# A change to a kernel

A Trainium2 kernel in raw Bass. Each change is traced through the code before it is run; then its result is given, and at the end why.

## The inputs

The reference program's inputs, by name, type and shape:

~~~text
x: float32 [4, 128, 512]
ctx_512: float32 [4, 2048, 256]
L0_xattn_Wq: float32 [512, 512]
L0_xattn_bq: float32 [512]
L0_xattn_Wk: float32 [256, 512]
L0_xattn_bk: float32 [512]
L0_xattn_Wv: float32 [256, 512]
L0_xattn_bv: float32 [512]
L0_attn_D: float32 [512]
L0_attn_Lambda_re: float32 [64]
L0_attn_Lambda_im: float32 [64]
L0_attn_log_dt: float32 [512]
L0_attn_W_re: float32 [512, 64]
L0_attn_W_im: float32 [512, 64]
L0_ffn_w_gate: float32 [512, 8]
L0_ffn_b_gate: float32 [8]
L0_ffn_W1: float32 [8, 512, 2048]
L0_ffn_b1: float32 [8, 2048]
L0_ffn_W2: float32 [8, 2048, 512]
L0_ffn_b2: float32 [8, 512]
~~~

## The kernel

This version passes the check below. Parts that the changes do not touch are left out, as marked.

~~~python
from contextlib import ExitStack
import concourse.bass as bass
from concourse import mybir
F32 = mybir.dt.float32
F32R = mybir.dt.float32r
I32 = mybir.dt.int32
U32 = mybir.dt.uint32
ALU = mybir.AluOpType
ACT = mybir.ActivationFunctionType
AX = mybir.AxisListType.X
P = 128
NB, LQ, D = 4, 128, 512
LK, DC = 2048, 256
NS = 64
NE, DM = 8, 2048
DCH, CCH, MCH = D // P, DC // P, DM // P
# ... lines 17 to 21 left out
MAXW = NE + (NB * LQ - NE) // P
HB_CH = 4
# ... lines 24 to 26 left out
BLOCKS = (("h", 0), ("h", 1), ("h", 2), ("o", 0), ("h", 3), ("o", 1), ("o", 2), ("o", 3))
PARTS = 2 * len(BLOCKS)
WHOLE = (6, 14, 15)
HALVED = PARTS - len(WHOLE)
# ... lines 31 to 41 left out
TABLE_COLS = _at
COLS = 148
K1 = 16
S_BANK = [0, 1, 2, 3]
T0, T1, T2, O_BANK = 4, 5, 6, 7
H_BANK, T_BANK, Y_BANK = (4, 5), (6, 7), 0
FILLS = [(S_BANK[d], ("wqk", d)) for d in range(DCH)]
FILLS += [((T0, T1, T2, O_BANK)[b], ("xnT", b)) for b in range(NB)]
FILLS += [(S_BANK[c], ("q", c)) for c in range(CCH)] + [(O_BANK, ("qb", 0))]
FILLS += [(S_BANK[j], ("s", 0, j)) for j in range(NQ)] + [(T0, ("qb", 1))]
for _b in range(NB - 1):
    for _j in range(NQ):
        FILLS += [((T1, T2)[_j % 2], ("pT", _b, _j)), (S_BANK[_j], ("s", _b + 1, _j))]
    FILLS.append((O_BANK, ("pv", _b)))
    if _b:
        FILLS += [(T0, ("anT", _b - 1)), (T0, ("av", _b - 1))]
FILLS += [(T1, ("pT", 3, 0)), (T2, ("pT", 3, 1)), (T0, ("anT", 2)), (T1, ("pT", 3, 2)), (O_BANK, ("pv", 3)),
          (T2, ("pT", 3, 3)), (T0, ("av", 2)), (T0, ("anT", 3)), (T0, ("av", 3))]
FILLS += [((*S_BANK, T1, T2)[_f % 6], ("k1", _f)) for _f in range(K1)]
FILLS += [(T1, ("uc", 0)), (T2, ("us", 0)), (T0, ("k2",)), (S_BANK[2], ("uc", 1)), (S_BANK[3], ("us", 1)),
          (S_BANK[0], ("k3", 0)), (S_BANK[1], ("k3", 1)), (O_BANK, ("uc", 2)), (T0, ("us", 2)), (S_BANK[0], ("y", 0)),
          (T1, ("uc", 3)), (T2, ("us", 3)), (S_BANK[1], ("y", 1)), (S_BANK[2], ("x2T", 0)), (S_BANK[3], ("y", 2)),
          (S_BANK[2], ("lg", 0)), (O_BANK, ("x2T", 1)), (T0, ("y", 3)), (O_BANK, ("lg", 1)), (T1, ("x2T", 2)),
          (T1, ("lg", 2)), (T2, ("x2T", 3)), (T2, ("lg", 3)), (S_BANK[0], ("route",))]
FILLS += [(S_BANK[c], ("xs", c)) for c in range(DCH)]
# ... lines 67 to 71 left out
def perceiver_layer(nc, x, ctx, ctx_turned, wq_t, wkb_t, bkq, wv, bv, log_dt, w_ri, lam, d_skip,
                    w_gate, b_gate, w1, b1, w2, b2, times, tables, out):
    x_rows = x.rearrange("(b t) h -> t b h", t=P)
    sorted_rows = nc.dram_tensor("sorted_rows", ((NB + 1) * P, D + 2), F32, kind="Internal").ap()
    with ExitStack() as stack:
        def sb(name, shape, dt=F32):
            return stack.enter_context(nc.sbuf_tensor(name, shape, dt))
        def sem(name):
            return stack.enter_context(nc.semaphore(name))
        bank = stack.enter_context(nc.psum_tensor("bank", [P, 8, 512], F32))
# ... lines 82 to 85 left out
        x_ext = sb("x_ext", [P, NB, D + 2])
        x_sb = x_ext[:, :, 0:D]
# ... lines 88 to 92 left out
        late = sb("late", [P, 5 * D])
        kfreq = late[:, 0:2 * D].rearrange("p (k h) -> p k h", k=2)
        wri = late[:, 2 * D:4 * D].rearrange("p (k h) -> p k h", k=2)
        dt_sb = late[:, 4 * D:5 * D]
        xs_t = late[:].rearrange("p (c n) -> p c n", c=DCH)
        small = sb("small", [P, 1024])
        tab = sb("tab", [P, TABLE_COLS])
        cols = sb("cols", [P, COLS])
        icols = sb("icols", [P, 24], I32)
        def table(name):
            lo, hi = TABLES[name]
            return tab[:, lo:hi]
# ... lines 105 to 109 left out
        b_tab = ring[:, 7, :].rearrange("p (b h) -> p b h", h=D)
        b_sin1 = ring[:, 6, :].rearrange("p (b h) -> p b h", h=D)
        k_parts = ring[:, 6, :].rearrange("p (b h) -> p b h", h=D)
        b_sin2 = work[:].rearrange("p (b h) -> p b h", h=D)
        xn2 = work[:, 0:2048].rearrange("p (b h) -> p b h", h=D)
        scratch = ring[:, 8:10, :].rearrange("p s n -> p (s n)")
        xn1 = scratch[:, 0:2048].rearrange("p (b h) -> p b h", h=D)
# ... lines 117 to 120 left out
        u_sb = scratch[:, 4096:6144].rearrange("p (b h) -> p b h", h=D)
# ... lines 122 to 132 left out
        wk_at = 4 * D - DCH * (DC + 1)
        wk_sb = late[:, wk_at:4 * D].rearrange("p (e c) -> p e c", e=DCH)
        spectra = [[half[:, i * D:(i + 1) * D] for i in range(4)] for half in (work[:, 2048:4096], probs)]
# ... lines 136 to 138 left out
        round_v = small[:].rearrange("p (a h) -> p a h", h=D)
        by_group = small[:].rearrange("p (g n) -> p g n", n=2 * HG)
        pad_rows = work[:, 0:D + 2]
        k_time = small[:, 0:D]
        b1_sb = small[:, 0:NE * MCH].rearrange("p (e c) -> p e c", e=NE)
        y_out = small[:, 512:1024]
        b2_sb = [work[:, i * D:(i + 1) * D] for i in range(NB2)]
        hid = [work[:, 2048 + i * D:2560 + i * D] for i in range(2)]
        w_hi = nc.alloc_sbuf_tensor_at("w_hi", [P, NSPLIT, 2, 512], F32R, offset=ring_at + NSLOT * 16384)
        w_lo = nc.alloc_sbuf_tensor_at("w_lo", [P, NSPLIT, 2, 512], F32R, offset=ring_at + (NSLOT + 1) * 16384)
        x_hi = nc.alloc_sbuf_tensor_at("x_hi", [P, DCH, P], F32R, offset=work_at + 3072 * 4)
        x_lo = nc.alloc_sbuf_tensor_at("x_lo", [P, DCH, P], F32R, offset=work_at + 3584 * 4)
        h_hi = nc.alloc_sbuf_tensor_at("h_hi", [P, 2, HB_CH, P], F32R, offset=hbuf_at)
        h_lo = nc.alloc_sbuf_tensor_at("h_lo", [P, 2, HB_CH, P], F32R, offset=work_at + 1024 * 4)
        xn2_hi = [w_hi[:, 2 + b // 2, b % 2, :] for b in range(NB)]
        xn2_lo = [w_lo[:, 2 + b // 2, b % 2, :] for b in range(NB)]
        onehot = nc.alloc_sbuf_tensor_at("onehot", [P, NB, D], F32R, offset=work_at)
# ... lines 156 to 173 left out
        logits = tab[:, TABLES["pick"][0]:TABLES["pick"][0] + NB * NE].rearrange("p (b e) -> p b e", e=NE)
        rt0 = TABLES["cos_f"][0]
        def route(i, n):
            return tab[:, rt0 + i:rt0 + i + n]
# ... lines 178 to 184 left out
        prob = x_ext[:, :, D:D + 1].rearrange("p b o -> p (b o)")
        token = x_ext[:, :, D + 1:D + 2].rearrange("p b o -> p (b o)").bitcast(U32)
        rt1 = TABLES["sin_f"][0]
        lexp = tab[:, rt1:rt1 + 32].rearrange("p (b e) -> p b e", e=NE)
        nwin = tab[:, rt1 + 32:rt1 + 40]
        cum9 = tab[:, rt1 + 40:rt1 + 49]
        slot_e = tab[:, rt1 + 57:rt1 + 89].rearrange("p (b e) -> p b e", e=NE)
        slot = tab[:, rt1 + 89:rt1 + 93]
        rt2 = TABLES["cos_t"][0]
        cum_prod = tab[:, rt2:rt2 + 72].rearrange("p (e f) -> p e f", f=NE)
        slot_k = tab[:, rt2 + 72:rt2 + 88].rearrange("p (b k) -> p b k", b=NB)
        off9 = tab[:, rt2 + 88:rt2 + 97]
        rt3 = TABLES["sin_t"][0]
        seq_before = tab[:, rt3:rt3 + (NB + 1) * NE].rearrange("p (b e) -> p b e", e=NE)
        win_i = icols[:, 0:NE + 1]
        off_i = icols[:, 9:17]
# ... lines 201 to 204 left out
        filled = [sem(f"bank{k}_filled") for k in range(8)]
        drained = [sem(f"bank{k}_drained") for k in range(8)]
# ... lines 207 to 215 left out
        half_ready, zeros_ready = sem("half_ready"), sem("zeros_ready")
# ... lines 217 to 228 left out
        windows_ready, rows_ready = sem("windows_ready"), sem("rows_ready")
        onehot_ready, pad_ready = sem("onehot_ready"), sem("pad_ready")
        x_hi_ready, xw_ready = sem("x_hi_ready"), sem("xw_ready")
        parts_used = sem("parts_used")
        hi_ready, lo_ready = sem("hi_ready"), sem("lo_ready")
        h_copied = [sem(f"h{p}_copied") for p in range(2)]
        t_filled = [sem(f"t{p}_filled") for p in range(2)]
        h_relu = [sem(f"h{p}_relu") for p in range(2)]
        h_hi_ready = [sem(f"h{p}_hi_ready") for p in range(2)]
        h_lo_ready = [sem(f"h{p}_lo_ready") for p in range(2)]
# ... lines 239 to 245 left out
        def after_fill(eng, what):
            b, n = FILL_NO[what]
            eng.wait_ge(filled[b], n)
        def after_read(eng, what):
            b, n = FILL_NO[what]
            eng.wait_ge(drained[b], n)
        def may_fill(eng, what):
            b, n = FILL_NO[what]
            if n > 1:
                eng.wait_ge(drained[b], n - 1)
            return bank[:, b, :]
        def did_fill(ins, what):
            ins.then_inc(filled[FILL_NO[what][0]], 1)
        def may_read(eng, what):
            after_fill(eng, what)
            return bank[:, FILL_NO[what][0], :]
        def did_read(ins, what):
            ins.then_inc(drained[FILL_NO[what][0]], 1)
        def sorted_tokens(eng, c, copy):
            src = may_read(eng, ("xs", c))
            did_read(copy(xs_t[:, c, 0:NB * P], src), ("xs", c))
        def window_row(offset, i):
            return nc.s_assert_within(offset + i * P, 0, NB * P,
                                      skip_runtime_bounds_check_because="windows cover only the tokens there are")
        def unit_of(e, n):
            what, i = BLOCKS[n // 2]
            return UNITS * e + (0 if what == "h" else 2) + i // 2
        def weight_part(e, n):
            what, i = BLOCKS[n // 2]
            g = n % 2
            half = ring[:, weight_place(unit_of(e, n)), :]
            if what == "h":
# ... lines 278 to 281 left out
        def wait_block(eng, w, what, i):
            back = i < 0
            n = 2 * BLOCKS.index((what, i % 4)) + 2
            eng.wait_ge(parts_used, PARTS * w + n + (0 if back else PARTS))
        def halved(n):
            return n + 1 - len([m for m in WHOLE if m <= n])
        def block_may_copy(eng, p, w, k):
            wait_block(eng, w, "h", 2 * k + p)
            if p == 0 or k == 1:
                eng.wait_ge(h_lo_ready[p], 2 * w + k + 1 if p == 0 else w + 2)
            before = 2 * k + p - 2
            if not {2 * BLOCKS.index(("o", before % 4)) + g for g in range(2)}.isdisjoint(WHOLE):
# ... lines 294 to 298 left out
        def _(sp):
# ... lines 300 to 303 left out
            sp.dma_start(tab[:], tables).then_inc(tab_loaded, 16)
# ... lines 305 to 342 left out
            sp.wait_ge(windows_ready, 1)
            last = [sp.value_load(win_i[0:1, e + 1:e + 2], min_val=0, max_val=MAXW) for e in range(NE)]
# ... lines 345 to 350 left out
            after_fill(sp, ("xs", DCH - 1))
            for e in range(NB2):
                load_b2(e)
            for j in range(NSLOT, NE * UNITS):
# ... lines 355 to 357 left out
                block = BLOCKS.index(("h" if u < 2 else "o", 2 * (u % 2) + 1))
# ... lines 359 to 364 left out
        def _(act):
# ... lines 366 to 375 left out
            def turns(first, last):
                for i in range(first, last):
# ... lines 378 to 381 left out
                    ins = act.activation(dst, heads(dt_sb), ACT.Identity, scale=step_ph[:, i:i + 1], bias=shift)
# ... lines 383 to 395 left out
            def weights_copy(d):
                src = may_read(act, ("wqk", d))
                act.activation(wqk[:, d, :], src[:, 0:DC], ACT.Identity)
                if d == DCH - 1:
                    act.activation(qbias, src[:, DC + 4:DC + 7], ACT.Identity)
                did_read(act.activation(wqb[:, d:d + 1], src[:, DC:DC + 1], ACT.Identity), ("wqk", d))
            def turned_rows(b):
                src = may_read(act, ("xnT", b))
                did_read(act.activation(xn1_t[:, :, b * P:(b + 1) * P], src.rearrange("p (c n) -> p c n", c=DCH),
                                        ACT.Identity), ("xnT", b))
# ... lines 406 to 411 left out
            after_read(act, ("wqk", DCH - 1))
            src = may_read(act, ("q", 0))
            did_read(act.activation(q_t[:, 0, :], src, ACT.Identity, bias=qbias[:, 0:1]), ("q", 0))
# ... lines 415 to 428 left out
            def turned_gate_rows(b):
                src = may_read(act, ("x2T", b))
                if b > 0:
                    after_fill(act, ("lg", b - 1))
                did_read(act.activation(xn2_t, src.rearrange("p (c n) -> p c n", c=DCH), ACT.Identity), ("x2T", b))
# ... lines 434 to 444 left out
            def b_magnitudes(first, last):
                act.wait_ge(a_mags_used, 3 if first >= 4 else 4)
                for k in range(first, last):
                    if k == 0:
                        act.wait_ge(wri_loaded, 16)
                        act.activation(b_tab[0:NS, 0, :], wri[0:NS, 0, :], ACT.Identity)
                        ins = act.activation(b_tab[NS:P, 0, :], wri[NS:P, 1, :], ACT.Identity, scale=-1.0)
# ... lines 452 to 455 left out
            def turned_probs(b, j):
# ... lines 457 to 459 left out
                did_read(act.activation(probs_t[:, KPQ * j:KPQ * j + KPQ, :],
                                        src.rearrange("p (k n) -> p k n", k=KPQ), ACT.Identity),
# ... lines 462 to 478 left out
            a_magnitudes(6, 7)
            turned_probs(1, 1)
            softmax_exp(1, 3)
            a_magnitudes(7, 10)
            turned_probs(1, 2)
            a_magnitudes(10, 12)
            turned_probs(1, 3)
            b_sines(1)
            softmax_exp(2, 0)
            softmax_exp(2, 1)
            turned_probs(2, 0)
            softmax_exp(2, 2)
            a_magnitudes(12, 13)
            turned_probs(2, 1)
            softmax_exp(2, 3)
            a_magnitudes(13, 16)
            turned_probs(2, 2)
            turned_probs(2, 3)
            b_magnitudes(4, 8)
            for j in range(NQ):
                softmax_exp(3, j)
            b_magnitudes(0, 2)
            turned_probs(3, 0)
            turned_probs(3, 1)
            b_magnitudes(2, 3)
            turned_probs(3, 2)
            turned_probs(3, 3)
            b_magnitudes(3, 4)
            src = may_read(act, ("k3", 1))
            did_read(act.activation(kfreq[:, 1, :], src, ACT.Identity), ("k3", 1))
            def rows_high(b):
                act.wait_ge(xn2_ready, b + 1)
                act.activation(xn2_hi[b], xn2[:, b, :], ACT.Identity).then_inc(xn2_hi_ready, 1)
            for b in range(NB):
                turned_gate_rows(b)
                rows_high(b)
            after_fill(act, ("k3", 1))
            act.dma_start(b1_sb, b1).then_inc(bias_loaded, 16)
# ... lines 517 to 523 stand in the diff
                unit = unit_of(e, n)
                act.wait_ge(place_loaded[weight_place(unit)], 16 * weight_count(unit))
                act.wait_ge(parts_used, PARTS * (w + 1) + n - NSPLIT + 1)
                if n == 2:
                    after_fill(act, ("xs", DCH - 1))
                act.activation(w_hi[:, n % NSPLIT, :, :], weight_part(e, n), ACT.Identity).then_inc(hi_ready, 1)
            def outputs_copy(w):
                act.wait_ge(parts_used, PARTS * w + PARTS)
                act.wait_ge(rows_sent, 16 * w + 16)
                act.wait_ge(sorted_sent, 16 * NB)
                act.wait_ge(x_rows_ready, w + 1)
                act.activation(y_out, bank[:, Y_BANK, :], ACT.Identity, scale=x_rows_w[:, D:D + 1]).then_inc(y_copied, 1)
            def block_copy(w, k):
                block_may_copy(act, 0, w, k)
                act.activation(hid[0], bank[:, H_BANK[0], :], ACT.Identity).then_inc(h_copied[0], 1)
            def block_relu(e, w, k):
                block_may_relu(act, 0, w, k)
                for i in range(HB_CH):
                    m = 2 * HB_CH * k + i
                    ins = act.activation(hid[0][:, i * P:(i + 1) * P], bank[:, T_BANK[0], i * P:(i + 1) * P], ACT.Relu,
                                         bias=b1_sb[:, e, m:m + 1])
                ins.then_inc(h_relu[0], 1)
            def block_high(w, i):
                p, k = i % 2, i // 2
                act.wait_ge(h_relu[p], 2 * w + k + 2)
                wait_block(act, w, "o", i - 2 if p == 0 else i - 4)
                act.activation(h_hi[:, p, :, :], hid[p].rearrange("p (m s) -> p m s", m=HB_CH), ACT.Identity) \
                    .then_inc(h_hi_ready[p], 1)
# ... lines 552 to 560 stand in the diff
                            split_high(e, w, n)
                        block_copy(w, 0)
                        for n in (7,):
                            split_high(e, w, n)
                        block_relu(e, w, 0)
                        block_high(w, 0)
                        for n in range(8, 10):
                            split_high(e, w, n)
                        block_high(w, 1)
                        for n in range(10, 12):
                            split_high(e, w, n)
                        block_copy(w, 1)
                        for n in range(12, 14):
                            split_high(e, w, n)
                        block_relu(e, w, 1)
                        block_high(w, 2)
            outputs_copy(bounds[NE])
        @block.vector
        def _(dve):
            steps = [0]
            def link(ins):
                steps[0] += 1
                ins.then_inc(dve_step, 1)
                dve.wait_ge(dve_step, steps[0])
            dve.memset(m_half, -0.5).then_inc(half_ready, 1)
            dve.memset(quarter, TWO_PI / 4).then_inc(half_ready, 1)
            dve.wait_ge(dt_ready, 2)
            dve.tensor_scalar(step_mag, step_l, decay, -1.0, ALU.mult, ALU.mult).then_inc(step_mag_ready, 1)
            dve.tensor_scalar(step_ph, step_l, lam_c[:, 1:2], 1.0 / TWO_PI, ALU.mult, ALU.mult) \
                .then_inc(step_ph_ready, 1)
            def phases(turns, whole, n, ready):
                dve.wait_ge(turns_ready, n)
                if n > 1:
                    dve.wait_ge(*((a_phase_ready, n - 1) if n <= AH // 2 + 1 else (b_phase_ready, n - AH // 2 - 1)))
                link(dve.tensor_scalar(whole, turns, ROUND, ROUND, ALU.add, ALU.subtract))
                dve.tensor_tensor(turns, whole, turns, ALU.subtract).then_inc(ready, 1)
            def a_phases(i):
                first, last = max(2 * i, 1), 2 * i + 2
# ... lines 599 to 643 left out
            after_read(dve, ("wqk", DCH - 1))
# ... lines 645 to 658 left out
            def a_table(i):
# ... lines 660 to 662 left out
                rows = a_tab[:, :, steps_of(4 * i + first, 4 * i + 4)]
                dve.tensor_tensor(rows, rows, a_mags[i][:, :, steps_of(first, 4)], ALU.mult).then_inc(a_mags_used, 1)
            def fine(i):
                return slice(max(4 * i, 1), 4 * i + 4)
            def b_weighted(i, k):
# ... lines 668 to 670 left out
                return dve.tensor_tensor(sines, sines, wri[:, k, :].unsqueeze(1).to_broadcast([P, sines.shape[1], D]),
                                         ALU.mult)
            def b_sum(i):
                rows = fine(i)
                return dve.tensor_tensor(b_sin1[:, rows, :], b_sin1[:, rows, :], b_sin2[:, rows, :], ALU.add)
            def b_table(i):
                rows = fine(i)
                dve.wait_ge(b_mags_ready, 2 - i)
                dve.tensor_tensor(b_tab[:, rows, :], b_tab[:, rows, :], b_sin1[:, rows, :], ALU.mult) \
# ... lines 680 to 704 left out
            def values_added(b):
                src = may_read(dve, ("av", b))
                did_read(dve.tensor_tensor(x_sb[:, b, :], src, x_sb[:, b, :], ALU.add), ("av", b))
                after_read(dve, ("av", b))
# ... lines 709 to 711 left out
            def freq_reads(b):
# ... lines 713 to 715 left out
                if b == 0:
                    after_read(dve, ("k3", 0))
                    after_read(dve, ("k3", 1))
# ... lines 719 to 722 left out
            def time_reads(b):
                src = may_read(dve, ("y", b))
                did_read(dve.tensor_tensor(x_sb[:, b, :], src, x_sb[:, b, :], ALU.add), ("y", b))
                after_read(dve, ("y", b))
# ... lines 727 to 729 left out
            def gate_reads(b):
                dve.wait_ge(gate_loaded, 32)
                src = may_read(dve, ("lg", b))
                did_read(dve.tensor_tensor(logits[:, b, :], src[:, 0:NE], bg_sb[:], ALU.add), ("lg", b))
# ... lines 734 to 736 left out
            after_read(dve, ("qb", 0))
# ... lines 738 to 750 left out
            after_read(dve, ("qb", 1))
# ... lines 752 to 830 left out
            after_read(dve, ("lg", 3))
# ... lines 832 to 840 left out
            seq_counts = src[:, NB * NE:2 * NB * NE].rearrange("p (b e) -> p b e", e=NE)
            for b in range(NB):
                link(dve.tensor_tensor(seq_before[:, b + 1, :], seq_before[:, b, :], seq_counts[:, b, :], ALU.add))
            counts = seq_before[:, NB, :]
            did_read(dve.tensor_tensor(slot_e, seq_before[:, 0:NB, :], ranks, ALU.add), ("route",))
            before = table("before_e").rearrange("p (e f) -> p e f", f=NE)
            link(dve.tensor_tensor(cum_prod, before, counts.unsqueeze(1).to_broadcast([P, NE + 1, NE]), ALU.mult))
            link(dve.tensor_reduce(off9, cum_prod, AX, ALU.add))
            dve.tensor_scalar(nwin, counts, P / 2 - 0.5, 1.0 / P, ALU.add, ALU.mult)
            after_read(dve, ("route",))
            link(dve.tensor_tensor(slot_e, slot_e, off9[:, 0:NE].unsqueeze(1).to_broadcast([P, NB, NE]), ALU.add))
            link(dve.tensor_tensor(slot_e, slot_e, hot, ALU.mult))
            link(dve.tensor_reduce(slot, slot_e, AX, ALU.add))
            link(dve.tensor_tensor(slot_k, slot.unsqueeze(2).to_broadcast([P, NB, NB]),
                                   table("blocks").unsqueeze(1).to_broadcast([P, NB, NB]), ALU.subtract))
            for b in range(NB):
                dve.tensor_tensor(onehot[:, b, :].rearrange("p (k s) -> p k s", k=NB),
                                  table("iota").unsqueeze(1).to_broadcast([P, NB, P]),
                                  slot_k[:, b, :].unsqueeze(2).to_broadcast([P, NB, P]), ALU.is_equal) \
                    .then_inc(onehot_ready, 1)
            link(dve.tensor_scalar(nwin, nwin, ROUND, None, ALU.add))
            link(dve.tensor_scalar(nwin, nwin, ROUND, None, ALU.subtract))
            link(dve.tensor_tensor(cum_prod, before, nwin.unsqueeze(1).to_broadcast([P, NE + 1, NE]), ALU.mult))
            link(dve.tensor_reduce(cum9, cum_prod, AX, ALU.add))
            dve.tensor_copy(win_i, cum9).then_inc(windows_ready, 1)
            dve.tensor_copy(off_i, off9[:, 0:NE]).then_inc(windows_ready, 1)
            dve.tensor_copy(row_i, slot).then_inc(rows_ready, 1)
            dve.tensor_copy(token, table("token")).then_inc(rows_ready, 1)
            one_ahead = [*h_copied, *t_filled, *h_relu, *h_lo_ready, y_added, x_rows_ready]
            for i, s in enumerate(one_ahead + PARTS * [parts_used]):
                dve.memset(spare[:, i:i + 1], 0.0).then_inc(s, 1)
            dve.wait_ge(lexp_ready, 1)
            link(dve.tensor_reduce(psum_e, lexp, AX, ALU.add))
            dve.reciprocal(prob, psum_e).then_inc(prob_ready, 1)
            dve.memset(xs_t[:, :, NB * P:], 0.0).then_inc(pad_ready, 1)
            dve.wait_ge(windows_ready, 2)
            bounds = [dve.value_load(win_i[0:1, 0:1], min_val=0, max_val=MAXW)]
            bounds.append(dve.value_load(win_i[0:1, 1:2], min_val=0, max_val=MAXW))
# ... lines 879 to 887 stand in the diff
                dve.tensor_copy(hid[1], bank[:, H_BANK[1], :]).then_inc(h_copied[1], 1)
            def block_relu(e, w, k):
                block_may_relu(dve, 1, w, k)
                for i in range(HB_CH):
                    m = HB_CH * (2 * k + 1) + i
                    ins = dve.tensor_scalar(hid[1][:, i * P:(i + 1) * P], bank[:, T_BANK[1], i * P:(i + 1) * P],
                                            b1_sb[:, e, m:m + 1], 0.0, ALU.add, ALU.max)
                ins.then_inc(h_relu[1], 1)
            def block_low(w, i):
                p, k = i % 2, i // 2
                dve.wait_ge(h_hi_ready[p], 2 * w + k + 1 if p == 0 else w + 1)
                dve.tensor_tensor(h_lo[:, p, :, :], hid[p].rearrange("p (m s) -> p m s", m=HB_CH), h_hi[:, p, :, :],
                                  ALU.subtract).then_inc(h_lo_ready[p], 1)
            def low_part(e, w, n):
                dve.wait_ge(hi_ready, HALVED * w + halved(n))
                dve.tensor_tensor(w_lo[:, n % NSPLIT, :, :], weight_part(e, n), w_hi[:, n % NSPLIT, :, :],
                                  ALU.subtract).then_inc(lo_ready, 1)
            def bias_added(e, w):
                dve.wait_ge(x_rows_loaded, 16 * w + 16)
                dve.wait_ge(b2_loaded[e % NB2], 16 * (e // NB2 + 1))
                dve.scalar_tensor_tensor(out=x_rows_w[:, 0:D], in0=b2_sb[e % NB2], scalar=x_rows_w[:, D:D + 1],
                                         in1=x_rows_w[:, 0:D], op0=ALU.mult, op1=ALU.add).then_inc(x_rows_ready, 1)
            for e in range(NE):
                if e > 0:
                    bounds.append(dve.value_load(win_i[0:1, e + 1:e + 2], min_val=0, max_val=MAXW))
                    offset = dve.value_load(off_i[0:1, e:e + 1], min_val=0, max_val=NB * P)
# ... lines 914 to 923 stand in the diff
                        block_relu(e, w, 0)
                        for n in range(8, 10):
                            low_part(e, w, n)
                        block_low(w, 1)
                        for n in range(10, 12):
                            low_part(e, w, n)
                        block_copy(w, 1)
                        for n in range(12, 14):
                            low_part(e, w, n)
                        block_low(w, 2)
                        block_relu(e, w, 1)
                        bias_added(e, w)
        @block.gpsimd
        def _(pool):
            def inverse_root(k):
                tiles = slice(0, NB) if k == 1 else slice((k - 2) % NB, (k - 2) % NB + 1)
                pool.wait_ge(var_ready, k)
                pool.tensor_tensor(rstd[:, tiles], var_eps[:, tiles], m_half[:, tiles], ALU.pow) \
                    .then_inc(rstd_ready, 1)
            pool.memset(pad_rows[:, 0:D + 1], 0.0).then_inc(zeros_ready, 1)
            pool.memset(pad_rows[:, D + 1:D + 2], 1.0).then_inc(zeros_ready, 1)
            pool.wait_ge(zeros_ready, 2)
            for i in range(2):
                rows = slice(i * P // 2, (i + 1) * P // 2)
                pool.dma_start(sorted_rows[NB * P:, :][rows], pad_rows[rows]).then_inc(rows_sent, 16)
            pool.memset(a_tab[0:NS, :, steps_of(0, 1)], 1.0).then_inc(coarse_start, 1)
            pool.memset(a_tab[NS:P, :, steps_of(0, 1)], 0.0).then_inc(coarse_start, 1)
            pool.wait_ge(coarse_start, 2)
# ... lines 952 to 970 stand in the diff
                        pool.wait_ge(x_rows_ready, w + 2)
                        pool.wait_ge(y_copied, w + 2)
                        pool.tensor_tensor(y_out, y_out, x_rows_w[:, 0:D], ALU.add).then_inc(y_added, 1)
                        pool.wait_ge(y_added, w + 2)
                        pool.tensor_tensor(rstd, m_half, m_half, ALU.mult)
                        pool.indirect_dma_start(out, bass.IndirectOffsetOnAxis(ap=x_rows_w[:, D + 1:D + 2].bitcast(U32), axis=0),
                                                y_out, None, bounds_check=NB * LQ - 1, oob_is_err=False) \
                            .then_inc(rows_sent, 16)
            pool.wait_ge(rows_sent, 16 * bounds[NE] + 32)
        @block.tensor
# ... lines 981 to 986 stand in the diff
                for e in range(DCH):
                    ins = pe.matmul(dst[:, 0:DC + 1], wq_sb[:, e, col_slice(d)], wk_sb[:, e, :],
                                    start=e == 0, stop=e == DCH - 1)
                if d == DCH - 1:
                    pe.wait_ge(bkq_loaded, 16)
                    for c in range(CCH):
                        for e in range(DCH):
                            pe.matmul(dst[:, DC + 4 + c:DC + 5 + c], wk_sb[:, e, col_slice(c)], bkq_sb[:, e, 1:2],
                                      start=e == 0, stop=e == DCH - 1)
                    pe.wait_ge(tab_loaded, 16)
                    pe.wait_ge(bkq_ready, 1)
                    ins = pe.matmul(dst[:, DC + 6:DC + 7], ones, bkq_sum, start=True, stop=True)
                did_fill(ins, ("wqk", d))
            for b in range(NB):
                dst = may_fill(pe, ("xnT", b))
                pe.wait_ge(xn1_ready, b + 1)
                for c in range(DCH):
                    ins = pe.transpose(dst[:, col_slice(c)], xn1[:, b, col_slice(c)], ident)
                did_fill(ins, ("xnT", b))
            for d in range(DCH):
                after_read(pe, ("wqk", d))
            for b in range(NB):
                after_read(pe, ("xnT", b))
            for c in range(CCH):
                dst = may_fill(pe, ("q", c))
                for d in range(DCH):
                    ins = pe.matmul(dst, wqk[:, d, col_slice(c)], xn1_t[:, d, :], start=d == 0, stop=d == DCH - 1)
                did_fill(ins, ("q", c))
            def key_bias(k, batches):
                dst = may_fill(pe, ("qb", k))
                for b in batches:
                    for d in range(DCH):
                        ins = pe.matmul(dst[:, b:b + 1], xn1_t[:, d, col_slice(b)], wqb[:, d:d + 1],
                                        start=d == 0, stop=d == DCH - 1)
                did_fill(ins, ("qb", k))
            key_bias(0, (0,))
            def scores(b, j):
                dst = may_fill(pe, ("s", b, j))
                if j == 0:
                    pe.wait_ge(place_loaded[2 * (b % 2)], 16 * (b // 2 + 1))
                for c in range(CCH):
                    if b == 0 and j == 0:
                        after_read(pe, ("q", c))
                    ins = pe.matmul(dst, q_t[:, c, col_slice(b)], ctx_t[b][:, c, 512 * j:512 * (j + 1)],
                                    start=c == 0, stop=c == CCH - 1)
                did_fill(ins, ("s", b, j))
            def turn_probs(b, j):
                after_read(pe, ("s", b, j))
                dst = may_fill(pe, ("pT", b, j))
                for k in range(KPQ):
                    ins = pe.transpose(dst[:, col_slice(k)], probs[:, col_slice(KPQ * j + k)], ident)
                did_fill(ins, ("pT", b, j))
            def probs_context(b, quarters=range(NQ)):
                for j in quarters:
                    if j == 0:
                        may_fill(pe, ("pv", b))
                        pe.wait_ge(place_loaded[2 * (b % 2) + 1], 16 * (b // 2 + 1))
                    dst = bank[:, O_BANK, 0:DC]
                    after_read(pe, ("pT", b, j))
                    for k in range(KPQ * j, KPQ * j + KPQ):
                        ins = pe.matmul(dst, probs_t[:, k, :], ctx_sb[b][:, k, :], start=k == 0, stop=k == KCH - 1)
                    if j == NQ - 1:
                        did_fill(ins, ("pv", b))
            def kernel_products(f):
                dst = may_fill(pe, ("k1", f))
# ... lines 1052 to 1055 left out
                did_fill(ins, ("k1", f))
            def kernel_in_time():
                dst = may_fill(pe, ("k2",))
                pe.wait_ge(d_loaded, 16)
                pe.matmul(dst, ident[0:1, :], d_sb, start=True, stop=False)
                for f in range(K1 - 6, K1):
                    after_read(pe, ("k1", f))
# ... lines 1063 to 1066 left out
                did_fill(ins, ("k2",))
            def kernel_in_frequency():
                after_read(pe, ("k2",))
                for i in range(2):
                    dst = may_fill(pe, ("k3", i))
                    did_fill(pe.matmul(dst, table(("cos_f", "sin_f")[i]), k_time, start=True, stop=True), ("k3", i))
            def turn_values(b):
                dst = may_fill(pe, ("anT", b))
                after_read(pe, ("pv", b))
                for c in range(CCH):
                    ins = pe.transpose(dst[:, col_slice(c)], an[:, col_slice(c)], ident)
                did_fill(ins, ("anT", b))
            def values(b):
                dst = may_fill(pe, ("av", b))
                pe.wait_ge(wv_loaded, 16)
                pe.wait_ge(bv_loaded, 16)
                after_read(pe, ("anT", b))
# ... lines 1084 to 1086 left out
                did_fill(ins, ("av", b))
            def to_frequency(b):
                pe.wait_ge(u_ready, b + 1)
                for what, name in ((("uc", b), "cos_f"), (("us", b), "sin_f")):
                    dst = may_fill(pe, what)
                    did_fill(pe.matmul(dst, table(name), u_sb[:, b, :], start=True, stop=True), what)
            def to_time(b):
                after_read(pe, ("uc", b))
                after_read(pe, ("us", b))
                dst = may_fill(pe, ("y", b))
# ... lines 1097 to 1100 left out
                did_fill(pe.matmul(dst, table("sin_t"), sin2, start=False, stop=True), ("y", b))
            def turn_gate_rows(b):
                pe.wait_ge(xn2_ready, b + 1)
                dst = may_fill(pe, ("x2T", b))
                for c in range(DCH):
                    ins = pe.transpose(dst[:, col_slice(c)], xn2[:, b, col_slice(c)], ident)
                did_fill(ins, ("x2T", b))
            def gate(b):
                dst = may_fill(pe, ("lg", b))
                pe.wait_ge(gate_loaded, 32)
                after_read(pe, ("x2T", b))
                for c in range(DCH):
                    ins = pe.matmul(dst[:, 0:NE], xn2_t[:, c, :], wg_sb[:, c, :], start=c == 0, stop=c == DCH - 1)
                did_fill(ins, ("lg", b))
# ... lines 1115 to 1120 left out
                    scores(b + 1, j)
                    if b and j == 0:
                        turn_values(b - 1)
                    if b and j == 1:
                        values(b - 1)
                probs_context(b)
            turn_probs(3, 0)
            turn_probs(3, 1)
            turn_values(2)
            turn_probs(3, 2)
            probs_context(3, (0,))
            turn_probs(3, 3)
            values(2)
            probs_context(3, (1, 2, 3))
            pe.wait_ge(coarse_start, 2)
            pe.wait_ge(a_mags_used, 4)
            pe.wait_ge(b_tab_ready, 2)
            for f in range(4):
                kernel_products(f)
            turn_values(3)
            for f in range(4, 8):
                kernel_products(f)
            values(3)
            for f in range(8, K1):
                kernel_products(f)
            to_frequency(0)
            kernel_in_time()
            to_frequency(1)
            kernel_in_frequency()
            to_frequency(2)
            to_time(0)
            to_frequency(3)
            to_time(1)
            turn_gate_rows(0)
            to_time(2)
            gate(0)
            turn_gate_rows(1)
            to_time(3)
# ... lines 1159 to 1164 stand in the diff
            pe.wait_ge(hot_ready, 1)
# ... lines 1166 to 1180 stand in the diff
                        unit = unit_of(e, n)
# ... lines 1182 to 1198 stand in the diff
                pe.wait_ge(h_relu[p], 2 * w + k + 1)
                for c in range(HB_CH):
                    ins = pe.transpose(bank[:, T_BANK[p], col_slice(c)], hid[p][:, col_slice(c)], ident)
# ... lines 1202 to 1212 stand in the diff
                pe.wait_ge(drained[b], FILL_COUNT[b])
# ... lines 1214 to 1220 stand in the diff
                        hidden(e, w, 2)
                        turn_hidden(w, 1)
                        pe.wait_ge(y_copied, w + 1)
                        output(e, w, 0)
                        hidden(e, w, 3)
                        turn_hidden(w, 2)
                        output(e, w, 1)
                        turn_hidden(w, 3)
                        output(e, w, 2)
                        output(e, w, 3)
def shape_tables():
    import numpy as np
    t = np.zeros((P, TABLE_COLS), np.float32)
    def put(name, value):
        lo, hi = TABLES[name]
        t[:, lo:hi] = value
    p = np.arange(P)
    angle = np.pi * (((2 * p[None, :] + 1) * p[:, None]) % (4 * P)) / (2 * P)
    put("ident", np.eye(P))
    put("ones", 1.0)
    put("cos_f", np.cos(angle))
    put("sin_f", np.sin(angle))
    put("cos_t", np.cos(angle.T) / P)
    put("sin_t", np.sin(angle.T) / P)
    put("pick", np.arange(P + BL - 1)[None, :] == (BL * (p // HG) + BL - 1)[:, None])
    put("own", np.arange(HG)[None, :] == (p % HG)[:, None])
    put("earlier", p[:, None] < p[None, :])
    put("iota", np.arange(P))
    put("blocks", P * np.arange(NB))
    put("token", P * np.arange(NB)[None, :] + p[:, None])
    put("rank_e", NE - np.arange(NE))
    put("before_e", (np.arange(NE)[None, :] < np.arange(NE + 1)[:, None]).ravel())
    return t
def time_tables():
    import numpy as np
    p = np.arange(P)
    times = np.tile(np.concatenate([BL * np.arange(AH), np.arange(BL)]), (P, 1))
    turns = np.where(p[:, None] < NS, [[0.25, 0.25, 0.5]], [[0.0, 0.5, 0.75]])
    return np.concatenate([times, turns], 1).astype(np.float32)
def kernel(**inputs):
# ... lines 1261 to 1267 left out
    arrays = {
        "x": g["x"].reshape(NB * LQ, D),
# ... lines 1270 to 1279 left out
        "d_skip": g["L0_attn_D"].reshape(1, D),
# ... lines 1281 to 1290 left out
    args = [nc.dram_tensor(k, v.shape, mybir.dt.from_np(v.dtype), kind="ExternalInput").ap()
            for k, v in arrays.items()]
    out = nc.dram_tensor("out", (NB * LQ, D), F32, kind="ExternalOutput").ap()
    perceiver_layer(nc, *args, out)
    r = run_bass_kernel_spmd(nc, [arrays], core_ids=[0])
    return r.results[0]["out"].reshape(NB, LQ, D)
~~~

## The check

Each version is built for the chip and then run in the instruction-level simulator with its race detector on. The run must end, and the outputs must be finite and agree with the reference within bounds. A version can fail by a data race, a semaphore race, a deadlock, NaN or inf, wrong values, a read of memory that it has not written, or a refusal by the build. The simulator fills memory that was never written with NaN and refuses most reads of bytes that still belong to an earlier tile.

## Change 1, to the kernel above

~~~diff
--- before.py
+++ after.py
@@ -517,7 +517,8 @@
             act.wait_ge(lsub_ready, 1)
             act.activation(lexp, lsub, ACT.Exp).then_inc(lexp_ready, 1)
             act.wait_ge(windows_ready, 2)
-            bounds = [act.value_load(win_i[0:1, e:e + 1], min_val=0, max_val=MAXW) for e in range(NE + 1)]
+            bounds = [act.value_load(win_i[0:1, e:e + 1], min_val=0, max_val=MAXW) for e in range(2)]
+            offset = act.value_load(off_i[0:1, 0:1], min_val=0, max_val=NB * P)
             for c in range(0, DCH, 2):
                 sorted_tokens(act, c, lambda dst, src: act.activation(dst, src, ACT.Identity))
             def split_high(e, w, n):
@@ -552,9 +553,18 @@
             act.wait_ge(bias_loaded, 16)
             act.wait_ge(rows_sent, 32)
             for e in range(NE):
+                if e > 0:
+                    bounds.append(act.value_load(win_i[0:1, e + 1:e + 2], min_val=0, max_val=MAXW))
+                    offset = act.value_load(off_i[0:1, e:e + 1], min_val=0, max_val=NB * P)
                 with act.If(bounds[e] < bounds[e + 1]):
                     with act.Fori(bounds[e], bounds[e + 1]) as w:
-                        for n in range(4):
+                        split_high(e, w, 0)
+                        for c in range(DCH):
+                            after_read(act, ("xs", c))
+                        act.wait_ge(pad_ready, 1)
+                        x_win = xs_t[:, :, bass.ds(window_row(offset, w - bounds[e]), P)]
+                        act.activation(x_hi[:], x_win, ACT.Identity).then_inc(x_hi_ready, 1)
+                        for n in range(1, 4):
                             split_high(e, w, n)
                         outputs_copy(w)
                         for n in range(4, 6):
@@ -879,9 +889,6 @@
             offset = dve.value_load(off_i[0:1, 0:1], min_val=0, max_val=NB * P)
             for c in range(1, DCH, 2):
                 sorted_tokens(dve, c, dve.tensor_copy)
-            for c in range(DCH):
-                after_read(dve, ("xs", c))
-            dve.wait_ge(pad_ready, 1)
             dve.wait_ge(bias_loaded, 16)
             def block_copy(w, k):
                 block_may_copy(dve, 1, w, k)
@@ -914,10 +921,10 @@
                 with dve.If(bounds[e] < bounds[e + 1]):
                     with dve.Fori(bounds[e], bounds[e + 1]) as w:
                         x_win = xs_t[:, :, bass.ds(window_row(offset, w - bounds[e]), P)]
-                        dve.tensor_copy(x_hi[:], x_win).then_inc(x_hi_ready, 1)
+                        low_part(e, w, 0)
                         dve.wait_ge(x_hi_ready, w + 1)
                         dve.tensor_tensor(x_lo[:], x_win, x_hi[:], ALU.subtract).then_inc(xw_ready, 1)
-                        for n in (0, 1, 2, 3, 4, 5, 7):
+                        for n in (1, 2, 3, 4, 5, 7):
                             low_part(e, w, n)
                         block_copy(w, 0)
                         block_low(w, 0)
@@ -952,19 +959,20 @@
             pool.wait_ge(half_ready, 1)
             for k in range(2 * NB + 1):
                 inverse_root(k + 1)
-            pool.wait_ge(windows_ready, 2)
-            bounds = [pool.value_load(win_i[0:1, e:e + 1], min_val=0, max_val=MAXW) for e in range(NE + 1)]
-            offsets = [pool.value_load(off_i[0:1, e:e + 1], min_val=0, max_val=NB * P) for e in range(NE)]
             pool.wait_ge(rows_ready, 2)
             pool.wait_ge(prob_ready, 1)
             for b in range(NB):
                 pool.indirect_dma_start(sorted_rows, bass.IndirectOffsetOnAxis(ap=row_i[:, b:b + 1], axis=0),
                                         x_ext[:, b, :], None).then_inc(sorted_sent, 16)
             pool.wait_ge(sorted_sent, 16 * NB)
+            pool.wait_ge(windows_ready, 2)
+            bounds = [pool.value_load(win_i[0:1, 0:1], min_val=0, max_val=MAXW)]
             for e in range(NE):
+                bounds.append(pool.value_load(win_i[0:1, e + 1:e + 2], min_val=0, max_val=MAXW))
+                offset = pool.value_load(off_i[0:1, e:e + 1], min_val=0, max_val=NB * P)
                 with pool.If(bounds[e] < bounds[e + 1]):
                     with pool.Fori(bounds[e], bounds[e + 1]) as w:
-                        first_row = window_row(offsets[e], w - bounds[e])
+                        first_row = window_row(offset, w - bounds[e])
                         pool.wait_ge(y_copied, w + 1)
                         pool.wait_ge(rows_sent, 16 * w + 32)
                         pool.dma_start(x_rows_w, sorted_rows[bass.ds(first_row, P), :]).then_inc(x_rows_loaded, 16)
@@ -981,6 +989,9 @@
         def _(pe):
             def col_slice(c):
                 return slice(c * P, (c + 1) * P)
+            def keep_warm(n, row):
+                for _ in range(n):
+                    pe.matmul(bank[:, O_BANK, 0:row.shape[1]], row[:, 0:P], row, start=True, stop=True)
             pe.wait_ge(qk_loaded, 32)
             for d in range(DCH):
                 dst = may_fill(pe, ("wqk", d))
@@ -1159,6 +1170,8 @@
             gate(1)
             turn_gate_rows(2)
             gate(2)
+            after_read(pe, ("lg", 1))
+            keep_warm(2, tab[:, 0:2 * P])
             turn_gate_rows(3)
             gate(3)
             dst = may_fill(pe, ("route",))
@@ -1166,15 +1179,20 @@
             pe.matmul(dst[:, 0:NB * NE], table("earlier"), hot_2d, start=True, stop=True)
             ins = pe.matmul(dst[:, NB * NE:2 * NB * NE], ones, hot_2d, start=True, stop=True)
             did_fill(ins, ("route",))
-            for c in range(DCH):
-                dst = may_fill(pe, ("xs", c))
-                for b in range(NB):
+            keep_warm(4, tab[:, 0:2 * P])
+            def sorting(c, batches):
+                for b in batches:
+                    dst = may_fill(pe, ("xs", c)) if b == 0 else bank[:, S_BANK[c], :]
                     pe.wait_ge(onehot_ready, b + 1)
                     pe.wait_ge(xn2_lo_ready, b + 1)
                     pe.matmul(dst, xn2_hi[b][:, col_slice(c)], onehot[:, b, :], start=b == 0, stop=False)
                     ins = pe.matmul(dst, xn2_lo[b][:, col_slice(c)], onehot[:, b, :], start=False, stop=b == NB - 1)
-                did_fill(ins, ("xs", c))
-            def products(e, w, what, i, dst, rows, start, stop):
+                if b == NB - 1:
+                    did_fill(ins, ("xs", c))
+            for batches in (range(0, 2), range(2, NB)):
+                for c in range(DCH):
+                    sorting(c, batches)
+            def products(e, w, what, i, dst, rows, start, stop, low_rows, high_rows):
                 for g in range(2):
                     n = 2 * BLOCKS.index((what, i)) + g
                     if n in WHOLE:
@@ -1182,17 +1200,23 @@
                         pe.wait_ge(place_loaded[weight_place(unit)], 16 * weight_count(unit))
                         terms = [(hid[i % 2][:, col_slice(2 * g + c)], weight_part(e, n)[:, c, :]) for c in range(2)]
                     else:
-                        pe.wait_ge(lo_ready, HALVED * w + halved(n))
+                        high_rows()
+                        pe.wait_ge(hi_ready, HALVED * w + halved(n))
                         terms = [(rows(x, 2 * g + c), part[:, n % NSPLIT, c, :])
                                  for x, part in ((0, w_hi), (1, w_hi), (0, w_lo)) for c in range(2)]
                     for q, (kept, moved) in enumerate(terms):
+                        if n not in WHOLE and q == 2:
+                            low_rows()
+                        if n not in WHOLE and q == 4:
+                            pe.wait_ge(lo_ready, HALVED * w + halved(n))
                         ins = pe.matmul(dst, kept, moved,
                                         start=start and g == 0 and q == 0, stop=stop and g == 1 and q == len(terms) - 1)
                     ins.then_inc(parts_used, 1)
             def hidden(e, w, i):
                 p, k = i % 2, i // 2
                 pe.wait_ge(h_copied[p], 2 * w + k + 1)
-                products(e, w, "h", i, bank[:, H_BANK[p], :], lambda x, d: (x_hi, x_lo)[x][:, d, :], True, True)
+                products(e, w, "h", i, bank[:, H_BANK[p], :], lambda x, d: (x_hi, x_lo)[x][:, d, :], True, True,
+                         lambda: pe.wait_ge(xw_ready, w + 1), lambda: pe.wait_ge(x_hi_ready, w + 1))
             def turn_hidden(w, i):
                 p, k = i % 2, i // 2
                 pe.wait_ge(h_copied[p], 2 * w + k + 2)
@@ -1202,11 +1226,10 @@
                 ins.then_inc(t_filled[p], 1)
             def output(e, w, i):
                 p, k = i % 2, i // 2
-                if i == 3:
-                    pe.wait_ge(h_relu[p], 2 * w + k + 2)
-                else:
-                    pe.wait_ge(h_lo_ready[p], 2 * w + k + 2 if p == 0 else w + 2)
-                products(e, w, "o", i, bank[:, Y_BANK, :], lambda x, c: (h_hi, h_lo)[x][:, p, c, :], i == 0, i == 3)
+                low = 2 * w + k + 2 if p == 0 else w + 2
+                pe.wait_ge(h_relu[p], 2 * w + k + 2)
+                products(e, w, "o", i, bank[:, Y_BANK, :], lambda x, c: (h_hi, h_lo)[x][:, p, c, :], i == 0, i == 3,
+                         lambda: pe.wait_ge(h_lo_ready[p], low), lambda: pe.wait_ge(h_hi_ready[p], low - 1))
             pe.wait_ge(windows_ready, 2)
             bounds = [pe.value_load(win_i[0:1, e:e + 1], min_val=0, max_val=MAXW) for e in range(NE + 1)]
             for b in range(8):
@@ -1214,7 +1237,6 @@
             for e in range(NE):
                 with pe.If(bounds[e] < bounds[e + 1]):
                     with pe.Fori(bounds[e], bounds[e + 1]) as w:
-                        pe.wait_ge(xw_ready, w + 1)
                         hidden(e, w, 0)
                         hidden(e, w, 1)
                         turn_hidden(w, 0)
~~~

### Trace

1. The hunks, in order.
- ACT preamble: two bounds and one `offset` instead of nine bounds.
- ACT loop: per-expert `value_load`; ACT writes `x_hi` from `xs_t` between `split_high` 0 and 1.
- DVE preamble: loses the xs `after_read` waits and `pad_ready`.
- DVE loop: `low_part` 0 replaces the `x_hi` copy; n=0 leaves the later list.
- Pool: bounds and offsets are loaded later, per expert.
- PE: `keep_warm` writes bank 7 (`O_BANK`), columns 0:256, from `tab[:, 0:256]`, two trips and then four.
- PE sorting: two passes over batches, in banks 0..3.
- PE `products`: waits split into `high_rows`, `hi_ready`, `low_rows`, `lo_ready`; `hidden`, `output` and the loop head follow.

2. ACT registers. `bounds` starts with indices 0 and 1; e=1 appends 2, e=7 appends 8, so `outputs_copy(bounds[NE])` has its entry. `off_i` is read after `windows_ready` 2, whose two increments belong to `win_i` and `off_i`. The appends stand outside the `If`, so a skipped expert still loads them. Pool appends 1..8 over e=0..7, and its final `bounds[NE]` exists. This closes.

3. Does ACT read `xs_t` complete? ACT waits `after_read` for c=0..3 and `pad_ready` 1. Copies c=1,3 come from DVE before its loop, and the pad memset precedes them on DVE, so neither waits on ACT's window. DVE's read of `x_win` follows `dve.wait_ge(x_hi_ready, w + 1)`, so the removed waits are carried through ACT.

4. Who last used the `x_hi` bytes, work columns 3072:3584? In the first window it was `spectra`, read by PE for "y". All xs banks drained implies PE finished earlier matmuls (the Trainium skill's TensorE page states that MATMULs complete in program order). In later windows, `split_high(e, w, 0)` waits for 16(w+1)-NSPLIT+1. `w_hi` holds NSPLIT*1024 words of 4 bytes and `w_lo` starts 16384 bytes on, so NSPLIT=4 fits. With 16 increments ahead, 13 parts of the previous window are done. `BLOCKS` gives h3 parts 8 and 9, so every reader in PE is past. DVE's subtraction read of `x_hi` precedes `xw_ready`, which PE took before h0's third term. No overwrite remains open.

5. `x_lo`: DVE writes it after `low_part` 0 and `x_hi_ready`, both following that same ACT wait. Closed likewise.

6. Can `low_part` 0, now before the xs waits, overwrite live bytes? It writes `w_lo` slot 0. If NSLOT is 8, as `scratch = ring[:, 8:10, :]` suggests, that is `u_sb` space, read by PE in `to_frequency`; `xn2_lo` uses slots 2 and 3. DVE has already done `sorted_tokens` for c=3, the last PE fill, so all those matmuls are complete. Slots 1..3 are written after `x_hi_ready`. Nothing is lost.

7. Sorting. Pass one runs c=0..3 with batches 0,1; pass two batches 2,3. Each c has its own bank, so the start at b=0 clears only its own group. `may_fill` runs at b=0; at b=2 the plain bank is used. After the loop b is 1, then 3, so `did_fill` fires once per c, and c=3 remains last, which SP's `after_fill` and the n==2 wait rely on. `onehot_ready` needs DVE only past route, whose fill is already signalled. No cycle.

8. `keep_warm` in bank 7. The fills there end with ("lg", 1), and `after_read(pe, ("lg", 1))` precedes the first call, so no reader is live. The later writer is `turn_hidden`, also PE. Can that wait hang? lg 1 was issued two steps earlier and its DVE read needs only `gate_loaded` and that fill in the printed lines. Operand columns 0:256: `TABLES` is left out; `shape_tables` puts ident first and ones second, and each serves as a 128-wide operand. DVE overwrites cos_f, sin_f, cos_t, sin_t and pick, which would matter only if one of them lay there; the printed order does not suggest it. fp32 with 256 columns fits one bank.

9. `products`. The six terms are x_hi*w_hi at q=0,1, x_lo*w_hi at q=2,3 and x_hi*w_lo at q=4,5. `high_rows` and `hi_ready` stand before q=0, `low_rows` before q=2 and `lo_ready` before q=4. The argument order (xw, then x_hi) matches the `low_rows, high_rows` signature. ACT increments `hi_ready` in the order 0..5,7..13; halved(7)=7 agrees with skipping part 6, halved(13)=13.

10. Is a `w_hi` or `w_lo` half rewritten early? Part n-4 increments `parts_used` only after its q=4 wait on `lo_ready`, so DVE has read `w_hi`. For n=10, slot 2 was last used by part 2, since 6 is whole; 7 parts done covers it. For n=2 of the next window slot 2 was last used by part 10, and 15 parts are done.

11. `output` counts. `h_relu` starts one ahead: i=0 waits 2w+2, i=2 waits 2w+3, both met by ACT's two relus. `h_hi_ready` starts at 0: p=0 waits 2w+k+1 with two `block_high` per window; p=1 waits w+1 with one. `h_lo_ready` is one ahead, `low` = 2w+k+2 or w+2. Output 3 is whole (14, 15) and reads `hid[1]` after relu. Part 6 now runs before `h_lo_ready`; it reads only `hid[0]` and weights. Could `hid[0]` be rewritten too soon? `block_may_copy` waits `h_lo_ready` and has a branch for a whole part of the earlier output; its body is left out.

12. Deadlock in the window: ACT's `x_hi` needs 13 previous parts; DVE needs `hi_ready` and `x_hi_ready`; PE needs those. At w=0 the 16 preset increments satisfy 13. ACT n=4 waits part 0, which needs only halves 0, both already issued. `outputs_copy` keeps its place, and h0 does not wait on it. No cycle appears.

13. Weighing: the riskiest new access is ACT's write of `x_hi` across windows, closed by the `parts_used` wait in `split_high` 0 standing directly before it. The unprinted `TABLES` layout leaves a small doubt. The forecast is a pass.

Verdict before the run: it passes the check (chance of passing: 87 in 100).

### Result

The version passed the check. It also gave the right result on a Trainium2 chip.

## Why change 1 passed

A near version failed with a data race:

~~~text
RaceCondition: Single-core race (core 0)
READ(h_hi_53) without proper synchronization with prior op WRITE(h_hi_53) which is Activation instruction #133, but this READ is only synchronized with Activation instructions through #132.
Prior Instruction I-685 : ACT Activation wait:S[parts_used]>=R[Activation_tmp_682] out=[dt.float32r@h_hi_53_set:[[1024, 128], [1, 512]]] in=[dt.float32@work_set+2048:[[4096, 128], [1, 512]], 0, 1, 0] func=ActivationFunctionType.Identity  update:S[h0_hi_ready]++1
[cut]
~~~

From that version to this one (the hunks that bear on the fault; 3 others are left out):

~~~diff
--- before.py
+++ after.py
@@ -1195,5 +1193,5 @@
                 for c in range(DCH):
                     sorting(c, batches)
-            def products(e, w, what, i, dst, rows, start, stop, low_rows):
+            def products(e, w, what, i, dst, rows, start, stop, low_rows, high_rows):
                 for g in range(2):
                     n = 2 * BLOCKS.index((what, i)) + g
@@ -1203,4 +1201,5 @@
                         terms = [(hid[i % 2][:, col_slice(2 * g + c)], weight_part(e, n)[:, c, :]) for c in range(2)]
                     else:
+                        high_rows()
                         pe.wait_ge(hi_ready, HALVED * w + halved(n))
                         terms = [(rows(x, 2 * g + c), part[:, n % NSPLIT, c, :])
@@ -1229,10 +1228,7 @@
                 p, k = i % 2, i // 2
                 low = 2 * w + k + 2 if p == 0 else w + 2
-                if 2 * BLOCKS.index(("o", i)) in WHOLE:
-                    pe.wait_ge(h_relu[p], 2 * w + k + 2)
-                else:
-                    pe.wait_ge(h_hi_ready[p], low - 1)
+                pe.wait_ge(h_relu[p], 2 * w + k + 2)
                 products(e, w, "o", i, bank[:, Y_BANK, :], lambda x, c: (h_hi, h_lo)[x][:, p, c, :], i == 0, i == 3,
-                         lambda: pe.wait_ge(h_lo_ready[p], low))
+                         lambda: pe.wait_ge(h_lo_ready[p], low), lambda: pe.wait_ge(h_hi_ready[p], low - 1))
             pe.wait_ge(windows_ready, 2)
             bounds = [pe.value_load(win_i[0:1, e:e + 1], min_val=0, max_val=MAXW) for e in range(NE + 1)]
~~~

The easiest place to break was output 0. With `WHOLE = (6, 14, 15)`, block ("o", 0) has index 3, so its part 6 is whole and reads `hid[0]`, while its part 7 is halved and reads `h_hi`. One block therefore reads two different buffers, and a wait on `h_relu` alone does not cover both.

The near version chose per block: `if 2 * BLOCKS.index(("o", i)) in WHOLE` is true for o0, so it waited only on `h_relu`. Part 7's first two terms then read `h_hi` with `hi_ready` and `h_relu` behind them. On ACT, `split_high` 7 and `block_relu(e, w, 0)` both come before `block_high(w, 0)`, so neither wait covers that write.

The message fits: the unordered write is ACT #133, `h_hi` from work+2048 (`hid[0]`), incrementing `h0_hi_ready`, with the read synchronized only through #132. That #132 is the last relu, and that the unnamed reader is part 7's matmul, is likely: o1 and o2 had the `h_hi_ready` wait, and o3 is whole.

The passing version calls `high_rows()` in the branch of every halved part. For part 7 it waits `h_hi_ready[0]` at 2w+1, which `block_high(w, 0)` supplies. The rule comes from the code and the message: a read of another engine's write must wait on that writer's increment, or on one that can only come after it.

The trace in hindsight. Steps 9 and 11 decided it: the waits before q=0 and the `h_hi_ready` counts. Neither said that part 7 needs this wait because `hi_ready` and `h_relu` both come before `block_high(w, 0)`, and step 13 ranked `x_hi` as riskiest instead.

Step 12, "needs only halves 0", is false: part 0 also waits on `h_copied[0]`, `x_hi_ready` and `xw_ready`. No cycle follows, since ACT writes `x_hi` before its n=4. Step 8, "two steps earlier", is false: `gate(1)` is the third call before that wait.

Steps 6 (NSLOT), 8 (`TABLES`) and 11 (`block_may_copy`) leaned on left-out lines; the pass shows no failure from them in the checked run.

To carry over. When one combined wait is split so that parts of a block read different buffers, check each part's first read against the increment of that buffer's own writer, especially where a block mixes a whole part and a halved one.
